# A change to a kernel

A Trainium2 kernel in raw Bass. Each change is traced through the code before it is run; then its result is given, and at the end why.

## The kernel

This version passes the check below. Parts that the changes do not touch are left out, as marked.

~~~python
from contextlib import ExitStack
import numpy as np
import concourse.bass as bass
from concourse import mybir
P = 128
D = 128
SEQS = 16
S = 256
TILES = SEQS * S // P
HEADS = 16
DH = D // HEADS
SLOTS = 4
EPS = 1e-5
E0 = 8
F = 512
FC = F // P
CAP0 = SEQS * S
ROOM0 = CAP0 + S
GROUPS0 = 2 * SEQS + E0 - 1
# ... lines 20 to 25 stand in the diff
U32 = mybir.dt.uint32
ALU = mybir.AluOpType
ACT = mybir.ActivationFunctionType
AX = mybir.AxisListType
# ... lines 30 to 33 left out
class Seq:
    def __init__(self, n, slot, least, turn):
        self.n, self.slot, self.least, self.turn = n, slot, least, turn
    def back(self, k):
        return self.n - (k if isinstance(self.n, int) else min(k, self.least))
def sweep(eng, lags, step, n=SEQS, lead=0):
    def peeled(s):
        step(lambda k: Seq(s - k, (s - k) % SLOTS, s - k, (s - k) // SLOTS) if 0 <= s - k < n else None)
    first = lags - 1 + lead
    full = n - first
    for s in range(first):
        peeled(s)
    with eng.Fori(0, full // SLOTS) as i:
        for c in range(SLOTS):
            s0 = first + c
            step(lambda k: Seq(SLOTS * i + (s0 - k), (s0 - k) % SLOTS, s0 - k,
                               i + (s0 - k) // SLOTS))
    for s in range(first + full // SLOTS * SLOTS, n + lags - 1):
        peeled(s)
# ... lines 53 to 56 left out
        self.res, self.res_sb = slots("res", [P, 2, D]), sem("res_sb" + name)
# ... lines 58 to 64 left out
def wait(eng, sem, n):
    if isinstance(n, int) and n <= 0:
        return
    eng.wait_ge(sem, n)
def wait_apart(eng, sem, n, passed):
    wait(eng, sem, n)
    eng.sem_inc(passed, 1)
def post_norm_stack(nc, x, mats, cols, rows, router0, pack0,
                    w_l3, wo_l3, gate, pack3, out):
    with ExitStack() as ctx:
        def sb(name, shape, dt=F32, at=ctx):
            return at.enter_context(nc.sbuf_tensor(name, shape, dt))
        def sem(name):
            return ctx.enter_context(nc.semaphore(name))
        xg = sb("xg", [P, TILES, D])
# ... lines 80 to 83 left out
        ident = sb("ident", [P, P])
        ident16 = sb("ident16", [P, P], BF16)
        ones = sb("ones", [P, P])
        upto = sb("upto", [P, 2, P])
        hide_k = sb("hide_k", [P, P], BF16)
# ... lines 89 to 101 stand in the diff
        LD = 64
        rw0 = sb("rw0", [P, E0])
        rw3 = sb("rw3", [P, E3])
        wl = sb("wl", [P, 3, LD])
        wo = sb("wo", [P, D])
        iota_e = sb("iota_e", [P, EM])
        iota_g = sb("iota_g", [P, NG])
        base0 = sb("base0", [P, 2, E0])
        base3 = sb("base3", [P, 2, E3])
# ... lines 111 to 117 stand in the diff
        lg = [sb(f"lg{i}", [P, 2, EM]) for i in range(2)]
        top = [sb(f"top{i}", [P, 2, 8]) for i in range(2)]
        topi = [sb(f"topi{i}", [P, 2, 8], U32) for i in range(2)]
# ... lines 121 to 125 left out
        pick = [sb(f"pick{i}", [P, 2, 2, EM]) for i in range(2)]
        pl = [sb(f"pl{i}", [P, 4, 2]) for i in range(2)]
# ... lines 128 to 134 stand in the diff
        run = [sb(f"run{i}", [P, EM]) for i in range(2)]
        with ExitStack() as mem:
# ... lines 137 to 153 left out
        p0 = psum("p0", [P, 512])
# ... lines 155 to 158 left out
        passed = sem("passed")
        consts = sem("consts")
# ... lines 161 to 166 left out
        x_loaded = [sem(f"x_loaded{i}") for i in range(SLOTS)]
        xt_ps = sem("xt_ps")
# ... lines 169 to 198 left out
        CONSTS = 11
        cleared = sem("cleared")
        xr_loaded = [sem(f"xr_loaded{i}") for i in range(SLOTS)]
# ... lines 202 to 210 left out
        def load_x(sp, q, done, normed):
            if normed == "mixed":
                wait_apart(sp, mixed.ln_x, 2 * (q.n + 1), passed)
            else:
                if normed:
                    wait_apart(sp, ln_x, 2 * (normed - SEQS + q.n + 1), passed)
                else:
                    sp.wait_ge(x_first, 16)
# ... lines 219 to 229 stand in the diff
        def norm_stats(dve, q, done, of=None):
            of = of or every
            dve.wait_ge(of.res_sb, done + q.n + 1)
            for t in range(2):
                nc.vector.bn_stats(of.st[q.slot][:, t, :], of.res[q.slot][:, t, :]).then_inc(of.ln_st, 1)
            for t in range(2):
                wait_apart(dve, of.ln_st, 2 * (done + q.n) + 1 + t, passed)
                nc.vector.bn_aggr(of.mv[q.slot][:, t, :], of.st[q.slot][:, t, :]).then_inc(of.ln_mv, 1)
        def norm_rstd(pool, q, done, of=None):
            of = of or every
            wait_apart(pool, of.ln_mv, 2 * (done + q.n + 1), passed)
            nc.gpsimd.tensor_scalar(of.ve[q.slot][:, :, :], of.mv[q.slot][:, :, 1:2], EPS, None,
                                    ALU.add).then_inc(of.ln_ve, 1)
            pool.wait_ge(of.ln_ve, done + q.n + 1)
            nc.gpsimd.tensor_tensor(of.rstd[q.slot][:, :, :], of.ve[q.slot][:, :, :],
                                    half[:, :].unsqueeze(2), ALU.pow).then_inc(of.ln_rs, 1)
# ... lines 246 to 255 left out
        def heads_sync(sp, a, g, n, routed):
            def step(at):
# ... lines 258 to 264 left out
                if (q := at(1)):
# ... lines 266 to 268 left out
                    wait_apart(sp, to_scr, 16 * (a + q.n + 1), passed)
                    wait_apart(sp, ts_ps, 16 * (a + q.back(3)), passed)
                    sp.wait_ge(stack_zero, SLOTS * (2 if a == 0 else 3))
                    for first, n_rows in ((0, 24), (24, 16), (40, 8)):
                        src = scr[q.slot, 0:n_rows // DH, 0].rearrange("t (d h) k -> t d (h k)", h=HEADS)
                        sp.dma_start(qs[q.slot][first:first + n_rows, :, :].rearrange("r h k -> r (h k)"), src).then_inc(stacked[q.slot], 16)
                        src = scr[q.slot, 3 - n_rows // DH, 1].rearrange("(d h) k -> d (h k)", h=HEADS)
                        sp.dma_start(ks[q.slot][first:first + n_rows, :, :].rearrange("r h k -> r (h k)"),
                                     src.unsqueeze(0).to_broadcast([n_rows // DH, DH, HEADS * S])
                                     ).then_inc(stacked[q.slot], 16)
# ... lines 279 to 285 stand in the diff
                b, kt = j // 2, j % 2
                pe.wait_ge(stacked[q.slot], SPLITS * (a // SLOTS + q.turn + 1))
                pe.wait_ge(mrows[q.slot], 32 * (a // SLOTS + q.turn + 1))
# ... lines 289 to 335 left out
            def between(at, j, u):
# ... lines 337 to 371 left out
                if routed and (j, u) == (3, 0) and (q := at(5)):
# ... lines 373 to 376 left out
                    if at(4):
# ... lines 378 to 386 stand in the diff
                        if at(5):
                            pe.wait_ge(xrt_sb, at(5).n + 1)
                        ranks_tensor(pe, q, 0, E0, p0[:, S:S + 2 * E0])
                    if (q := at(5)):
# ... lines 391 to 394 left out
                        if at(4):
                            pe.wait_ge(res_sb, n_of(layer) + at(4).n + 1)
# ... lines 397 to 424 left out
            def step(at):
                for j in range(8):
                    for u in range(2):
                        if (q := at(2) if j >= T0 else at(3)):
                            scores_t(q, (j - T0) % 8, u)
                        if (q := at(1) if j >= M0 else at(2)):
                            scores_m(q, (j - M0) % 8, u)
                        between(at, j, u)
                    if (q := at(2) if j >= V0 else at(3)):
                        times_v(q, (j - V0) % 8)
# ... lines 435 to 579 left out
        def heads_pool(pool, a, n, layer, routed):
# ... lines 581 to 585 left out
            def step(at):
                if (q := at(4)):
# ... lines 588 to 594 stand in the diff
                    nc.gpsimd.tensor_tensor(rem[s][:, :, :], qk[s][:, :, :], parts[s][:, 0, :, :],
# ... lines 596 to 599 left out
                if layer == 0 and (q := at(3)):
# ... lines 601 to 603 left out
                    wait(pool, res_sb, q.back(3))
                    for t in range(2):
                        ins = nc.gpsimd.tensor_tensor(xb[q.slot][:, t:t + 1, :], xg[:, bass.ds(2 * q.n + t, 1), :],
# ... lines 607 to 613 stand in the diff
            kq = [sb(f"kq{i}", [P, 2, S], F32, mem) for i in range(2)]
# ... lines 615 to 660 left out
            def step(at):
                if (q := at(0)):
                    copy_xt(act, q, g)
                at = behind(at, 1)
                if (q := at(1)):
                    s = q.slot % 2
                    act.wait_ge(s1_nb, 2 * q.n + 2)
                    wait(act, y1_ps, q.back(1))
                    for t in range(2):
                        nc.scalar.activation(e1[s][:, t, :], (pt1, pm1)[s][:, t * S:t * S + S], ACT.Exp,
                                             bias=nb1[s][:, t:t + 1], scale=1.0 / D,
                                             accum_out=sum1[s][:, t:t + 1]).then_inc(e1_sb, 1)
                if (q := at(0)):
                    act.wait_ge(kq_ps, q.n + 1)
                    wait(act, s1_ps, q.back(1))
                    for i, b in enumerate(("bq1", "bk1")):
                        nc.scalar.activation(kq[q.slot % 2][:, i, :], p1[:, i * S:i * S + S], ACT.Identity,
                                             bias=col(b)).then_inc(kq_sb, 1)
            sweep(act, 6, step)
        def single_vector(dve, n):
# ... lines 681 to 749 left out
            def step(at):
                if (q := at(0)):
                    copy_xt(act, q, g)
                    act.wait_ge(xt_sb, g + q.n + 1)
                    wait(act, mix_sb, 2 * (a + q.back(1)))
                    for c in range(2):
                        nc.scalar.mul(before[q.slot % 2][:, c, :], xt[q.slot][:, 0:S],
                                      omu[:, 2 * layer - 2 + c:2 * layer - 1 + c]).then_inc(before_sb, 1)
                at = behind(at, 1)
                if (q := at(1)):
                    act.wait_ge(r_ps, a + q.n + 1)
                    nc.scalar.activation(rs[q.slot][:, :, :], p1[:, 0:S].rearrange("p (t d) -> p t d", t=2),
                                         ACT.Sigmoid).then_inc(r_sb, 1)
                    act.wait_ge(k_ps, a + q.n + 1)
                    wait(act, ka_sb, a + q.back(1))
                    nc.scalar.activation(kr[q.slot % 2][:, :], pt0[:, 0:S], ACT.Relu).then_inc(kr_sb, 1)
# ... lines 766 to 790 left out
            def step(at):
                at = behind(at, 1)
                if (q := at(1)):
                    s = q.slot % 2
                    pool.wait_ge(kr_sb, a + q.n + 1)
                    wait(pool, vf_ps, a + q.back(1))
                    nc.gpsimd.tensor_tensor(ka[s][:, :], kr[s][:, :], kr[s][:, :], ALU.mult).then_inc(ka_sb, 1)
                if (q := at(2)):
                    norm_rstd(pool, q, n)
            sweep(pool, 5, step)
        def norm_pool(pool, n, lags, lag):
            def step(at):
                if (q := at(lag)):
                    norm_rstd(pool, q, n)
# ... lines 805 to 901 left out
        def linear_vector(dve, n):
            def step(at):
# ... lines 904 to 941 left out
                if (q := at(2)):
# ... lines 943 to 947 left out
                    last.then_inc(res_sb, 1)
                    norm_stats(dve, q, n)
            sweep(dve, 5, step)
        def load_x_routed(sp, g, n, before, each):
            def step(at):
                if (q := at(0)):
                    wait_apart(sp, scattered[q.slot], before // SLOTS + each * q.turn, passed)
                    load_x(sp, q, g, n)
            sweep(sp, 3, step)
        def load_x_only(sp, lags, g, n):
            def step(at):
# ... lines 959 to 968 stand in the diff
        oh_sb, sel_sb, rank_ps, rank_sb, pick_sb, pl_sb = (sem(s) for s in (
# ... lines 970 to 972 left out
        zeroed = sem("zeroed")
        scattered = [sem(f"scattered{i}") for i in range(SLOTS)]
        def route_tensor(pe, a, g, E, rw):
            def step(at):
                if (q := at(0)):
                    wait(pe, xt_sb, g + q.n)
                    transpose_x(pe, q, g)
                if (q := at(1)):
                    ranks_tensor(pe, q, a, E, pt0)
                if (q := at(0)):
                    pe.wait_ge(xt_sb, g + q.n + 1)
                    wait(pe, lg_sb, a + q.n)
                    for t in range(2):
                        last = pe.matmul(p1[:, t * E:t * E + E], xt[q.slot][:, 1 + t * P:1 + t * P + P], rw[:, :],
                                         start=True, stop=True)
                    last.then_inc(lg_ps, 1)
            sweep(pe, 3, step)
        def route_scalar(act, a, g, E):
            def step(at):
                if (q := at(0)):
                    copy_xt(act, q, g)
                if (q := at(1)):
                    exp_gaps(act, q, a, E)
# ... lines 996 to 1030 left out
        def put(dve, q, a, E, choices, base, bank, part):
# ... lines 1032 to 1036 left out
            of_seq = bass.ds(2 * q.n, 2)
# ... lines 1038 to 1046 left out
            elif choices == 2:
                e2 = sm[s][:, 0, :]
                if part == 2:
# ... lines 1050 to 1052 left out
                    nc.vector.tensor_tensor(gs[s][:, :, 0:E], eg[s][:, :, 0:E], oh[s][:, 1, :, 0:E],
                                            ALU.mult).then_inc(wt_sb, 1)
                elif part == 3:
                    dve.wait_ge(rank_sb, k + 1)
                    for i in range(2):
                        nc.vector.tensor_tensor(pick[s][:, i, :, 0:E], oh[s][:, i, :, 0:E], rank[s][:, :, 0:E],
                                                ALU.mult).then_inc(pick_sb, 1)
                    dve.wait_ge(wt_sb, w0 + 1)
                    nc.vector.tensor_reduce(e2, gs[s][:, :, 0:E], AX.X, ALU.add).then_inc(wt_sb, 1)
                elif part == 4:
                    dve.wait_ge(pick_sb, 2 * (k + 1))
                    nc.vector.tensor_reduce(both, pick[s][:, :, :, 0:E], AX.X, ALU.add).then_inc(pl_sb, 1)
                    dve.wait_ge(wt_sb, w0 + 2)
                    nc.vector.tensor_scalar(sm[s][:, 1, :], e2, 1.0, None, ALU.add).then_inc(wt_sb, 1)
                elif part == 5:
# ... lines 1068 to 1075 stand in the diff
                    dve.wait_ge(wt_sb, w0 + 4)
                    nc.vector.tensor_tensor(weight[:, of_seq, 1:2], e2.unsqueeze(2), weight[:, of_seq, 0:1],
                                            ALU.mult).then_inc(wt_sb, 1)
            else:
                keep, lost, all_e, inv_e = (sm[s][:, i, :] for i in range(4))
                if part == 2:
                    dve.wait_ge(rank_ps, k + 1)
                    nc.vector.tensor_tensor(pick[s][:, 0, :, 0:E], oh[s][:, 0, :, 0:E], r,
                                            ALU.mult).then_inc(rank_sb, 1)
                    nc.vector.tensor_tensor(pick[s][:, 1, :, 0:E], oh[s][:, 0, :, 0:E], base[:, :, :],
                                            ALU.mult).then_inc(pick_sb, 1)
                    dve.wait_ge(eg_sb, k + 1)
                    nc.vector.tensor_reduce(all_e, eg[s][:, :, 0:E], AX.X, ALU.add).then_inc(wt_sb, 1)
                elif part == 3:
                    dve.wait_ge(rank_sb, k + 1)
                    dve.wait_ge(pick_sb, 2 * SEQS + q.n + 1)
                    nc.vector.tensor_reduce(both, pick[s][:, :, :, 0:E], AX.X, ALU.add).then_inc(pl_sb, 1)
                    dve.wait_ge(wt_sb, w0 + 1)
                    nc.vector.reciprocal(inv_e, all_e).then_inc(wt_sb, 1)
                elif part == 4:
                    dve.wait_ge(pl_sb, k + 1)
                    nc.vector.tensor_scalar(keep, pl[s][:, 0, :], float(CAP3), None, ALU.is_le).then_inc(wt_sb, 1)
                    nc.vector.scalar_tensor_tensor(pl[s][:, 2, :], pl[s][:, 0, :], float(CAP3), pl[s][:, 1, :],
                                                   ALU.min, ALU.add).then_inc(wt_sb, 1)
# ... lines 1100 to 1106 stand in the diff
                    dve.wait_ge(wt_sb, w0 + 6)
                    nc.vector.tensor_tensor(pl[s][:, 3, :], lost, keep, ALU.mult).then_inc(wt_sb, 1)
                elif part == 7:
                    dve.wait_ge(wt_sb, w0 + 7)
                    wait(dve, scattered[q.slot], 64 * (SEQS // SLOTS) + 32 * q.turn)
                    nc.vector.tensor_tensor(place[q.slot][:, 0, :], pl[s][:, 3, :], dump[:, of_seq],
                                            ALU.add).then_inc(place_sb, 1)
# ... lines 1114 to 1117 left out
            def step(at):
                for part in range(8):
                    if (q := at(0)):
                        choose(dve, q, a, E, choices, part)
                    if (q := at(1)):
                        put(dve, q, a, E, choices, base, pt0[:, 0:2 * E], part)
            sweep(dve, 3, step)
        def ranks_tensor(pe, q, a, E, bank):
            pe.wait_ge(sel_sb, a + q.n + 1)
            pe.wait_ge(seen_sb, a // SEQS + a + q.n + 1)
# ... lines 1128 to 1134 left out
        def exp_gaps(act, q, a, E):
# ... lines 1136 to 1153 stand in the diff
        up_i = sb("up_i", [P, E0], I32)
        grp_i = sb("grp_i", [P, E0], I32)
        grp = sb("grp", [P, E0])
        cum = sb("cum", [P, E0])
        past = sb("past", [P, NG, E0])
        spent = sb("spent", [P, NG, E0])
        g_e = sb("g_e", [P, NG])
        g_b = sb("g_b", [P, NG])
        g_j = sb("g_j", [P, NG])
# ... lines 1163 to 1173 stand in the diff
        def list_tensor(pe):
            pe.wait_ge(seen_sb, SEQS + 1)
            pe.wait_ge(lg_sb, SEQS)
            pe.matmul(p1[:, 0:E0], ones16[:, :], seen[0][:, 0:E0], start=True, stop=True).then_inc(count_ps, 1)
        def list_vector(dve):
            done = [0]
            def chain(ins):
                done[0] += 1
                ins.then_inc(list_sb, 1)
                dve.wait_ge(list_sb, done[0])
# ... lines 1184 to 1194 left out
            chain(v.tensor_tensor(spent[:, :, :], past[:, :, :], grp[:, :].unsqueeze(1).to_broadcast([P, NG, E0]),
                                  ALU.mult))
            chain(v.tensor_reduce(g_b[:, :], spent[:, :, :], AX.X, ALU.add))
            chain(v.tensor_tensor(g_j[:, :], iota_g[:, :], g_b[:, :], ALU.subtract))
            chain(v.tensor_scalar(g_o[:, :], g_j[:, :], float(S), None, ALU.mult))
            chain(v.scalar_tensor_tensor(g_b[:, :], g_e[:, :], float(ROOM0), g_o[:, :], ALU.mult, ALU.add))
            chain(v.tensor_copy(g_off[:, :], g_b[:, :]))
# ... lines 1202 to 1287 stand in the diff
                                  start=True, stop=True).then_inc(he_ps, 1)
                if (q := at(2)):
                    wait(pe, yt_sb, a + q.n)
# ... lines 1291 to 1295 left out
                if (q := at(3)):
                    pe.wait_ge(yt_sb, a + q.n + 1)
                    wait(pe, ye_sb, a + q.n)
# ... lines 1299 to 1302 left out
        def experts_scalar(act, a, T, n, biased):
            hb = [pt0, pt1, pm0, pm1]
            def step(at):
                if (q := at(1)):
                    wait(act, yt_ps, a + q.back(1))
                    for c in range(FC):
                        act.wait_ge(he_ps, 4 * (a + q.n) + c + 1)
                        nc.scalar.activation(he[q.slot % 2][:, c, 0:T], hb[c][:, 0:T], ACT.Gelu_apprx_tanh,
                                             bias=we[q.slot][:, B1_AT + c:B1_AT + c + 1] if biased else zero_col[:, :]
                                             ).then_inc(he_sb, 1)
# ... lines 1313 to 1323 stand in the diff
                    if biased:
                        nc.vector.tensor_scalar(yt[q.slot % 2][:, 0:T], po0[:, 0:T], we[q.slot][:, B2_AT:B2_AT + 1],
                                                None, ALU.add).then_inc(yt_sb, 1)
                    else:
# ... lines 1328 to 1376 stand in the diff
                            nc.vector.scalar_tensor_tensor(part[q.slot % 2][:, t:t + 1, :], yr[q.slot][:, t, 0:1, :],
                                                           wrow[q.slot][:, t, 0:1], src[:, t:t + 1, :],
                                                           ALU.mult, ALU.add).then_inc(part_sb, 1)
                        dve.wait_ge(part_sb, 2 * (q.n + 1))
                        src = part[q.slot % 2][:, :, :]
                    for t in range(2):
                        last = nc.vector.scalar_tensor_tensor(mixed.res[q.slot][:, t:t + 1, :],
                                                              yr[q.slot][:, t, choices - 1:choices, :],
                                                              wrow[q.slot][:, t, choices - 1:choices],
                                                              src[:, t:t + 1, :], ALU.mult, ALU.add)
                    last.then_inc(mixed.res_sb, 1)
# ... lines 1388 to 1400 stand in the diff
        @block.sync
        def _(sp):
            sp.dma_start(xg[:, 0:2 * FIRST, :], x[0:2 * FIRST].rearrange("t p d -> p t d")).then_inc(x_first, 16)
            sp.dma_start(wm[:, :, :], mats.rearrange("p (m d) -> p m d", d=D)).then_inc(w_in, 16)
            sp.dma_start(cv[:, :], cols).then_inc(w_in, 16)
            sp.dma_start(row1[:, :], rows).then_inc(w_in, 16)
# ... lines 1407 to 1411 left out
            sp.dma_start(xg[:, 2 * FIRST:, :], x[2 * FIRST:].rearrange("t p d -> p t d")).then_inc(x_in, 16)
# ... lines 1413 to 1424 stand in the diff
            load_x_only(sp, 4, 5 * N, 5 * N)
            load_x_routed(sp, 6 * N, 6 * N, 64 * N, 32)
            experts_sync(sp, NG, False)
            store_out(sp, N)
        @block.tensor
        def _(pe):
            pe.wait_ge(w_in, W_IN)
            pe.wait_ge(consts, CONSTS)
# ... lines 1433 to 1457 left out
        def _(dve):
            for i in range(SLOTS):
# ... lines 1460 to 1462 left out
                nc.vector.memset(ks[i][MAX_AT:MAX_AT + 3, :, :].rearrange("p h k -> p (h k)").bitcast(F32),
                                 float(np.uint32(0x3F803F80).view(np.float32))).then_inc(consts_v, 1)
            dve.wait_ge(w_in, W_IN)
            nc.vector.tensor_scalar(omu[:, :], cv[:, COLS.index("mr1"):COLS.index("mr1") + 4], -1.0, 1.0,
                                    ALU.mult, ALU.add).then_inc(consts_v, 1)
# ... lines 1468 to 1474 left out
            count_from_zero()
# ... lines 1476 to 1482 stand in the diff
            linear_vector(dve, 5 * N)
# ... lines 1484 to 1497 stand in the diff
            for t in (upto[:, 0, :], upto16[:, :]):
                g.affine_select(out=t, in_=t, compare_op=ALU.is_ge, fill=0.0, base=0,
                                pattern=[[1, P]], channel_multiplier=-1).then_inc(consts, 1)
            g.affine_select(out=hide_k[:, :], in_=hide_k[:, :], compare_op=ALU.is_ge, fill=HIDE, base=0,
                            pattern=[[1, P]], channel_multiplier=-1).then_inc(consts, 1)
            g.affine_select(out=hide_q[:, :], in_=hide_q[:, :], compare_op=ALU.is_ge, fill=HIDE, base=0,
                            pattern=[[-1, P]], channel_multiplier=1).then_inc(consts, 1)
            ig = {"allow_small_or_imprecise_dtypes": True}
            g.iota(iota_e[:, :], [[1, EM]], base=0, channel_multiplier=0, **ig).then_inc(consts, 1)
            g.iota(iota_g[:, :], [[1, NG]], base=0, channel_multiplier=0, **ig).then_inc(consts, 1)
# ... lines 1508 to 1521 stand in the diff
    import concourse.bacc as _bacc
# ... lines 1523 to 1566 left out
~~~

## The check

Each version is built for the chip and then run in the instruction-level simulator with its race detector on. The run must end, and the outputs must be finite and agree with the reference within bounds. A version can fail by a data race, a semaphore race, a deadlock, NaN or inf, wrong values, a read of memory that it has not written, or a refusal by the build. The simulator fills memory that was never written with NaN and refuses most reads of bytes that still belong to an earlier tile.

## Change 1, to the kernel above

~~~diff
--- before.py
+++ after.py
@@ -20,6 +20,7 @@
 E3 = 16
 CAP3 = 320
 HIDE = -1e30
+RW = D + 4
 F32 = mybir.dt.float32
 BF16 = mybir.dt.bfloat16
 I32 = mybir.dt.int32
@@ -89,13 +90,13 @@
         hide_q = sb("hide_q", [P, P], BF16)
         half = sb("half", [P, 2])
         omu = sb("omu", [P, 4])
-        xs = [sb(f"xs{i}", [P, 2, D]) for i in range(SLOTS)]
+        xs = [sb(f"xs{i}", [P, 2, RW]) for i in range(SLOTS)]
         xt = [sb(f"xt{i}", [P, 1 + S]) for i in range(SLOTS)]
         every = Norm(sb, sem, "")
         mixed = Norm(sb, sem, "_m")
         res, res_sb, ln_x = every.res, every.res_sb, every.ln_x
         zero_col = sb("zero_col", [P, 1])
-        xr = [sb(f"xr{i}", [P, 2, D]) for i in range(SLOTS)]
+        xr = [sb(f"xr{i}", [P, 2, 2, RW]) for i in range(SLOTS)]
         xrt = [sb(f"xrt{i}", [P, S]) for i in range(2)]
         EM = max(E0, E3)
         NG = GROUPS0 + 1
@@ -111,7 +112,7 @@
         dump = sb("dump", [P, TILES])
         upto16 = sb("upto16", [P, P], BF16)
         ones16 = sb("ones16", [P, P], BF16)
-        zt = sb("zt", [P, CAP3])
+        zt = sb("zt", [P, CAP3 * RW // P])
         STACK, MAX_AT = 48, 96
         ks = [sb(f"ks{i}", [MAX_AT + 3, HEADS, S], BF16) for i in range(SLOTS)]
         va = [sb(f"va{i}", [P, 2, HEADS, 32]) for i in range(SLOTS)]
@@ -128,7 +129,6 @@
         gap = [sb(f"gap{i}", [P, 2, EM]) for i in range(2)]
         eg = [sb(f"eg{i}", [P, 2, EM]) for i in range(2)]
         place = [sb(f"place{i}", [P, 2, 2], U32) for i in range(SLOTS)]
-        places = sb("places", [P, TILES, 2], U32)
         weight = sb("weight", [P, TILES, 2])
         sm = [sb(f"sm{i}", [P, 4, 2]) for i in range(2)]
         gs = [sb(f"gs{i}", [P, 2, EM]) for i in range(2)]
@@ -219,11 +219,11 @@
                     if not (isinstance(q.n, int) and q.n < FIRST):
                         sp.wait_ge(x_in, 16)
             wait_apart(sp, xt_ps, done + q.back(3), passed)
-            sp.dma_start(xs[q.slot][:, :, :], xg[:, bass.ds(2 * q.n, 2), :]).then_inc(x_loaded[q.slot], 16)
+            sp.dma_start(xs[q.slot][:, :, 0:D], xg[:, bass.ds(2 * q.n, 2), :]).then_inc(x_loaded[q.slot], 16)
         def transpose_x(pe, q, done):
             pe.wait_ge(x_loaded[q.slot], 16 * (done // SLOTS + q.turn + 1))
-            pe.transpose(p0[:, 0:P], xs[q.slot][:, 0, :], ident[:, :])
-            pe.transpose(p0[:, P:S], xs[q.slot][:, 1, :], ident[:, :]).then_inc(xt_ps, 1)
+            pe.transpose(p0[:, 0:P], xs[q.slot][:, 0, 0:D], ident[:, :])
+            pe.transpose(p0[:, P:S], xs[q.slot][:, 1, 0:D], ident[:, :]).then_inc(xt_ps, 1)
         def copy_xt(act, q, done):
             act.wait_ge(xt_ps, done + q.n + 1)
             nc.scalar.copy(xt[q.slot][:, 1:1 + S], p0[:, 0:S]).then_inc(xt_sb, 1)
@@ -279,7 +279,9 @@
                 if routed and (q := at(5)):
                     wait_apart(sp, ln_x, 2 * (n + q.n + 1), passed)
                     wait_apart(sp, scattered[q.slot], 64 * q.turn, passed)
-                    sp.dma_start(xr[q.slot][:, :, :], xg[:, bass.ds(2 * q.n, 2), :]).then_inc(xr_loaded[q.slot], 16)
+                    for c in range(2):
+                        sp.dma_start(xr[q.slot][:, c, :, 0:D], xg[:, bass.ds(2 * q.n, 2), :]
+                                     ).then_inc(xr_loaded[q.slot], 16)
             sweep(sp, 6, step, lead=SLOTS if routed else 0)
         def heads_tensor(pe, a, g, causal, layer, routed):
             def scores_t(q, j, u):
@@ -378,9 +380,9 @@
                         pe.wait_ge(ont_sb, a + at(4).n + 1)
                     if at(7):
                         pe.wait_ge(rank_sb, at(7).n + 1)
-                    pe.wait_ge(xr_loaded[q.slot], 16 * (q.turn + 1))
-                    for t in range(2):
-                        last = pe.transpose(p0[:, t * P:t * P + P], xr[q.slot][:, t, :], ident[:, :])
+                    pe.wait_ge(xr_loaded[q.slot], 32 * (q.turn + 1))
+                    for t in range(2):
+                        last = pe.transpose(p0[:, t * P:t * P + P], xr[q.slot][:, 0, t, 0:D], ident[:, :])
                     last.then_inc(xrt_ps, 1)
                 if routed and (j, u) == (4, 1):
                     if (q := at(6)):
@@ -588,7 +590,8 @@
                     norm_rstd(pool, q, n)
                 if routed and (q := at(7)):
                     wait_apart(pool, place_sb, q.n + 1, passed)
-                    scatter(pool, q, 0, xr, xs0)
+                    number(pool, q, 0, xr[q.slot][:, :, :, D:D + 1])
+                    scatter(pool, q, 0, xr[q.slot][:, 0], xs0)
                 if (q := at(0)):
                     s = q.slot % 2
                     pool.wait_ge(parts_act, 2 * (a + q.n) + 1)
@@ -607,7 +610,7 @@
                                                       row("bo0").unsqueeze(1), ALU.add)
                     ins.then_inc(xb_sb, 1)
                 if routed and (q := at(7)):
-                    scatter(pool, q, 1, xr, xs0)
+                    scatter(pool, q, 1, xr[q.slot][:, 1], xs0)
             sweep(pool, 8 if routed else 5, step)
         pt0, pt1, pm0, pm1, po0, po1 = (b[:, i, :] for b in (pt, pm, po) for i in range(2))
         with ExitStack() as mem:
@@ -959,10 +962,10 @@
                 if (q := at(0)):
                     load_x(sp, q, g, n)
             sweep(sp, lags, step)
-        xs0 = nc.dram_tensor("sorted0", (E0 * ROOM0 + 8 * S, D), F32).ap()
-        ys0 = nc.dram_tensor("result0", (NG * S, D), F32).ap()
-        xs3 = nc.dram_tensor("sorted3", (E3 * CAP3 + SEQS * S, D), F32).ap()
-        ys3 = nc.dram_tensor("result3", (E3 * CAP3, D), F32).ap()
+        xs0 = nc.dram_tensor("sorted0", (E0 * ROOM0 + 8 * S, RW), F32).ap()
+        yd0 = nc.dram_tensor("result0", (1 + 2 * SEQS * S, D), F32).ap()
+        xs3 = nc.dram_tensor("sorted3", (E3 * CAP3 + SEQS * S, RW), F32).ap()
+        yd3 = nc.dram_tensor("result3", (1 + SEQS * S, D), F32).ap()
         DUMP = E3 * CAP3
         lg_ps, lg_sb, seen_sb, top_sb, topi_sb, topf_sb = (sem(s) for s in (
             "lg_ps", "lg_sb", "seen_sb", "top_sb", "topi_sb", "topf_sb"))
@@ -1068,8 +1071,6 @@
                     dve.wait_ge(pl_sb, k + 1)
                     wait(dve, scattered[q.slot], 64 * q.turn)
                     nc.vector.tensor_copy(place[q.slot][:, :, :], pl[s][:, 0:2, :]).then_inc(place_sb, 1)
-                    nc.vector.tensor_copy(places[:, of_seq, :].rearrange("p t c -> p c t"),
-                                          pl[s][:, 0:2, :]).then_inc(places_sb, 1)
                     dve.wait_ge(wt_sb, w0 + 3)
                     nc.vector.reciprocal(weight[:, of_seq, 0:1], sm[s][:, 1, :].unsqueeze(2)).then_inc(wt_sb, 1)
                 elif part == 6:
@@ -1100,7 +1101,6 @@
                 elif part == 5:
                     dve.wait_ge(wt_sb, w0 + 4)
                     nc.vector.tensor_tensor(lost, pl[s][:, 2, :], dump[:, of_seq], ALU.subtract).then_inc(wt_sb, 1)
-                    nc.vector.tensor_copy(places[:, of_seq, 0:1], pl[s][:, 2, :].unsqueeze(2)).then_inc(places_sb, 1)
                     nc.vector.tensor_tensor(weight[:, of_seq, 0:1], inv_e.unsqueeze(2), keep.unsqueeze(2),
                                             ALU.mult).then_inc(wt_sb, 1)
                 elif part == 6:
@@ -1136,18 +1136,22 @@
             s = q.slot % 2
             act.wait_ge(gap_sb, 2 * (a + q.n + 1))
             nc.scalar.activation(eg[s][:, :, 0:E], gap[s][:, :, 0:E], ACT.Exp).then_inc(eg_sb, 1)
-        def scatter(pool, q, i, rows_of, rows):
+        numbered = sem("numbered")
+        def number(pool, q, a, ids):
+            nc.gpsimd.tensor_scalar(ids, ids, float(SLOTS * S), None, ALU.add).then_inc(numbered, 1)
+            pool.wait_ge(numbered, a + q.n + 1)
+        def scatter(pool, q, i, tile, rows):
             for t in range(2):
                 pool.indirect_dma_start(
                     out=rows, out_offset=bass.IndirectOffsetOnAxis(ap=place[q.slot][:, i, t:t + 1], axis=0),
-                    in_=rows_of[q.slot][:, t, :], in_offset=None).then_inc(scattered[q.slot], 16)
-        sel2_sb, places_sb = sem("sel2_sb"), sem("places_sb")
-        def route_pool(pool, a, choices, rows):
+                    in_=tile[:, t, :], in_offset=None).then_inc(scattered[q.slot], 16)
+        sel2_sb = sem("sel2_sb")
+        def route_pool(pool, a, rows):
             def step(at):
                 if (q := at(2)):
                     wait_apart(pool, place_sb, a + q.n + 1, passed)
-                    for i in range(choices):
-                        scatter(pool, q, i, xs, rows)
+                    number(pool, q, a, xs[q.slot][:, :, D:D + 1])
+                    scatter(pool, q, 0, xs[q.slot], rows)
             sweep(pool, 3, step)
         count_f = sb("count_f", [P, E0])
         count_i = sb("count_i", [P, E0], I32)
@@ -1163,11 +1167,6 @@
         g_o = sb("g_o", [P, NG])
         g_exp = sb("g_exp", [P, NG], I32)
         g_off = sb("g_off", [P, NG], I32)
-        delta = sb("delta", [P, E0])
-        ends = sb("ends", [P, E0])
-        place_f = sb("place_f", [P, 2 * TILES])
-        shift = sb("shift", [P, 2 * TILES, E0])
-        moved = sb("moved", [P, 2 * TILES])
         count_ps, list_sb = sem("count_ps"), sem("list_sb")
         tails = sem("tails")
         LIST = 16
@@ -1202,86 +1201,69 @@
             chain(v.tensor_scalar(g_j[:, :], g_e[:, :], float(E0 - 1), None, ALU.min))
             chain(v.tensor_copy(g_exp[:, :], g_j[:, :]))
             assert done[0] == LIST
-            chain(v.tensor_scalar(delta[:, :], grp[:, :], float(S), -float(ROOM0), ALU.mult, ALU.add))
-            chain(v.tensor_scalar(ends[:, :], iota_e[:, 0:E0], float(ROOM0), float(ROOM0), ALU.mult, ALU.add))
-            flat = places[:, :, :].rearrange("p t c -> p (t c)")
-            wide = [P, 2 * TILES, E0]
-            chain(v.tensor_copy(place_f[:, :], flat))
-            chain(v.tensor_tensor(shift[:, :, :], ends[:, :].unsqueeze(1).to_broadcast(wide),
-                                  place_f[:, :].unsqueeze(2).to_broadcast(wide), ALU.is_le))
-            chain(v.tensor_tensor(shift[:, :, :], shift[:, :, :], delta[:, :].unsqueeze(1).to_broadcast(wide), ALU.mult))
-            chain(v.tensor_reduce(moved[:, :], shift[:, :, :], AX.X, ALU.add))
-            chain(v.tensor_tensor(flat, place_f[:, :], moved[:, :], ALU.add))
         def list_sync(sp):
             sp.wait_ge(list_sb, 1)
             for e in range(E0):
                 c = sp.value_load(count_i[0:1, e:e + 1], min_val=0, max_val=CAP0)
                 sp.dma_start(xs0[bass.ds(c + e * ROOM0, S), :].rearrange("(p r) d -> p (r d)", p=P),
-                             zt[:, 0:2 * D]).then_inc(tails, 16)
+                             zt[:, 0:2 * RW]).then_inc(tails, 16)
         W2_AT, B1_AT, B2_AT = F, F + FC * D, F + FC * D + FC
         we = [sb(f"we{i}", [P, B2_AT + 1]) for i in range(SLOTS)]
-        xe = [sb(f"xe{i}", [P, 4, D]) for i in range(SLOTS)]
+        xe = [sb(f"xe{i}", [P, 4, RW]) for i in range(SLOTS)]
+        to_row = [sb(f"to_row{i}", [P, 4], U32) for i in range(SLOTS)]
+        to_row_sb = sem("to_row_sb")
         xet = [sb(f"xet{i}", [P, CAP3]) for i in range(2)]
         he = [sb(f"he{i}", [P, FC, CAP3]) for i in range(2)]
         yt = [sb(f"yt{i}", [P, CAP3]) for i in range(2)]
         ye = [sb(f"ye{i}", [P, 4, D]) for i in range(SLOTS)]
         xet_ps, xet_sb, he_ps, he_sb, yt_ps, yt_sb, ye_ps, ye_sb = (sem(s) for s in (
             "xet_ps", "xet_sb", "he_ps", "he_sb", "yt_ps", "yt_sb", "ye_ps", "ye_sb"))
-        rows_in_sb = [sem(f"rows_in_sb{i}") for i in range(SLOTS)]
-        weights_in = [sem(f"weights_in{i}") for i in range(SLOTS)]
+        grp_in = [sem(f"grp_in{i}") for i in range(SLOTS)]
         grp_out = [sem(f"grp_out{i}") for i in range(SLOTS)]
+        IN = 16 * 2
         def pieces(T):
             k = next(k for k in range(1, T) if T % k == 0 and T // k <= P)
             return k, T // k
         def experts_sync(sp, a, first):
+            if first:
+                sp.wait_ge(tails, 16 * E0)
+                sp.wait_ge(zeroed, 16)
+                sp.wait_ge(list_sb, LIST)
+                for s in scattered:
+                    sp.wait_ge(s, 64 * SEQS // SLOTS)
+            else:
+                for s in scattered:
+                    sp.wait_ge(s, (64 + 32) * SEQS // SLOTS)
+                sp.wait_ge(zeroed, 32)
             T = S if first else CAP3
             k, m = pieces(T)
-            rows_in, rows_out = (xs0, ys0) if first else (xs3, ys3)
+            rows_in = xs0 if first else xs3
             packed, width = (pack0, B2_AT + 1) if first else (pack3, B1_AT)
-            def load_weights(slot, e):
-                sp.dma_start(we[slot][:, 0:width], packed[bass.ds(e, 1)].rearrange("e p w -> p (e w)")
-                             ).then_inc(weights_in[slot], 16)
-            if first:
-                sp.wait_ge(list_sb, LIST)
-            else:
-                for i in range(SLOTS):
-                    load_weights(i, i)
-            for s in scattered:
-                sp.wait_ge(s, 64 * SEQS // SLOTS if first else (64 + 32) * SEQS // SLOTS)
-            if first:
-                sp.wait_ge(tails, 16 * E0)
-            sp.wait_ge(zeroed, 16 if first else 32)
             def step(at):
                 if (q := at(0)):
                     if first:
+                        e = sp.value_load(g_exp[0:1, bass.ds(q.n, 1)], min_val=0, max_val=E0 - 1)
                         r = sp.value_load(g_off[0:1, bass.ds(q.n, 1)], min_val=0, max_val=E0 * ROOM0 + 7 * S)
                     else:
-                        r = q.n * CAP3
-                    wait_apart(sp, xet_ps, a + q.back(3), passed)
+                        e, r = q.n, q.n * CAP3
+                    wait_apart(sp, yt_sb, a + q.back(3), passed)
                     sp.dma_start(xe[q.slot][0:m, 0:k, :], rows_in[bass.ds(r, T), :].rearrange("(p t) d -> p t d", t=k)
-                                 ).then_inc(rows_in_sb[q.slot], 16)
-                if (q := at(1)) and (first or not (isinstance(q.n, int) and q.n < SLOTS)):
-                    e = sp.value_load(g_exp[0:1, bass.ds(q.n, 1)], min_val=0, max_val=E0 - 1) if first else q.n
-                    wait_apart(sp, yt_sb, a + q.back(3), passed)
-                    load_weights(q.slot, e)
-                if (q := at(6)):
-                    wait_apart(sp, ye_sb, a + q.n + 1, passed)
-                    sp.dma_start(rows_out[bass.ds(q.n * T, T), :].rearrange("(p t) d -> p t d", t=k),
-                                 ye[q.slot][0:m, 0:k, :]).then_inc(grp_out[q.slot], 16)
-            sweep(sp, 7, step, NG if first else E3, lead=0 if first else SLOTS - 1)
+                                 ).then_inc(grp_in[q.slot], 16)
+                    sp.dma_start(we[q.slot][:, 0:width], packed[bass.ds(e, 1)].rearrange("e p w -> p (e w)")
+                                 ).then_inc(grp_in[q.slot], 16)
+            sweep(sp, 1, step, NG if first else E3, lead=SLOTS)
         def experts_tensor(pe, a, T, n):
             hb = [pt0, pt1, pm0, pm1]
             k, m = pieces(T)
             def step(at):
                 if (q := at(0)):
                     wait(pe, xet_sb, a + q.n)
-                    pe.wait_ge(rows_in_sb[q.slot], 16 * (a // SLOTS + q.turn + 1))
+                    pe.wait_ge(grp_in[q.slot], IN * (a // SLOTS + q.turn + 1))
                     for i in range(k):
-                        last = pe.transpose(p0[:, i * m:i * m + m], xe[q.slot][0:m, i, :], ident[0:m, 0:m])
+                        last = pe.transpose(p0[:, i * m:i * m + m], xe[q.slot][0:m, i, 0:D], ident[0:m, 0:m])
                     last.then_inc(xet_ps, 1)
                 if (q := at(1)):
                     pe.wait_ge(xet_sb, a + q.n + 1)
-                    pe.wait_ge(weights_in[q.slot], 16 * (a // SLOTS + q.turn + 1))
                     for c in range(FC):
                         wait(pe, he_sb, 4 * (a + q.back(1)) + c + 1)
                         pe.matmul(hb[c][:, 0:T], we[q.slot][:, c * P:c * P + P], xet[q.slot % 2][:, 0:T],
@@ -1313,11 +1295,15 @@
             sweep(act, 4, step, n)
         def experts_vector(dve, a, T, n, biased):
             k, m = pieces(T)
+            outs = 0 if a == 0 else OUTS0
             def step(at):
                 if (q := at(0)):
                     dve.wait_ge(xet_ps, a + q.n + 1)
                     wait(dve, he_ps, 4 * (a + q.back(1)))
                     nc.vector.tensor_copy(xet[q.slot % 2][:, 0:T], p0[:, 0:T]).then_inc(xet_sb, 1)
+                    wait(dve, grp_out[q.slot], outs + 16 * k * q.turn)
+                    nc.vector.tensor_copy(to_row[q.slot][0:m, 0:k].unsqueeze(2), xe[q.slot][0:m, 0:k, D:D + 1]
+                                          ).then_inc(to_row_sb, 1)
                 if (q := at(2)):
                     dve.wait_ge(yt_ps, a + q.n + 1)
                     wait(dve, ye_ps, a + q.back(1))
@@ -1328,49 +1314,62 @@
                         nc.vector.tensor_copy(yt[q.slot % 2][:, 0:T], po0[:, 0:T]).then_inc(yt_sb, 1)
                 if (q := at(3)):
                     dve.wait_ge(ye_ps, a + q.n + 1)
-                    wait(dve, grp_out[q.slot], 16 * (a // SLOTS + q.turn))
+                    wait(dve, grp_out[q.slot], outs + 16 * k * q.turn)
                     nc.vector.tensor_copy(ye[q.slot][0:m, 0:k, :],
                                           po1[0:m, 0:k * D].rearrange("p (t d) -> p t d", t=k)).then_inc(ye_sb, 1)
             sweep(dve, 4, step, n, lead=0 if a else SLOTS)
-        at_row = [sb(f"at_row{i}", [P, 2, 2], U32) for i in range(SLOTS)]
         wrow = [sb(f"wrow{i}", [P, 2, 2]) for i in range(SLOTS)]
         yr = [sb(f"yr{i}", [P, 2, 2, D]) for i in range(SLOTS)]
         part = [sb(f"part{i}", [P, 2, D]) for i in range(2)]
-        row_at, wrow_sb, part_sb = (sem(s) for s in ("row_at", "wrow_sb", "part_sb"))
+        wrow_sb, part_sb = sem("wrow_sb"), sem("part_sb")
         gathered = [sem(f"gathered{i}") for i in range(SLOTS)]
-        def gather_pool(pool, a, choices, rows, outs_done, then=None):
+        OUTS0 = 16 * 2 * NG // SLOTS
+        OUTS3 = 16 * 4 * E3 // SLOTS
+        def experts_pool(pool, a, T, n, rows):
+            k, m = pieces(T)
+            if a:
+                pool.wait_ge(zeroed, 48)
+            def step(at):
+                if (q := at(3)):
+                    pool.wait_ge(to_row_sb, a + q.n + 1)
+                    wait_apart(pool, ye_sb, a + q.n + 1, passed)
+                    for i in range(k):
+                        pool.indirect_dma_start(
+                            out=rows, out_offset=bass.IndirectOffsetOnAxis(ap=to_row[q.slot][0:m, i:i + 1], axis=0),
+                            in_=ye[q.slot][0:m, i, :], in_offset=None).then_inc(grp_out[q.slot], 16)
+            sweep(pool, 4, step, n, lead=0 if a else SLOTS)
+        def combine_sync(sp, a, choices, rows, outs_done, lags, then):
             for s in grp_out:
-                pool.wait_ge(s, outs_done // SLOTS)
+                sp.wait_ge(s, outs_done)
+            def step(at):
+                if (q := at(0)):
+                    wait_apart(sp, mixed.res_sb, a + q.back(3), passed)
+                    for c in range(choices):
+                        sp.dma_start(yr[q.slot][:, :, c, :],
+                                     rows[bass.ds(1 + c * SEQS * S + q.n * S, S), :].rearrange("(t p) d -> p t d", p=P)
+                                     ).then_inc(gathered[q.slot], 16)
+                then(at)
+            sweep(sp, lags, step)
+        def combine_pool(pool, a, then=None):
             def step(at):
                 if then:
                     then(behind(at, 6))
                 if (q := at(3)):
                     norm_rstd(pool, q, a, mixed)
-                if (q := at(1)):
-                    pool.wait_ge(row_at, a + q.n + 1)
-                    wait_apart(pool, mixed.res_sb, a + q.back(3), passed)
-                    for t in range(2):
-                        for i in range(choices):
-                            pool.indirect_dma_start(
-                                out=yr[q.slot][:, t, i, :], out_offset=None, in_=rows,
-                                in_offset=bass.IndirectOffsetOnAxis(ap=at_row[q.slot][:, t, i:i + 1], axis=0)
-                            ).then_inc(gathered[q.slot], 16)
             sweep(pool, 12 if then else 5, step)
-        def gather_vector(dve, a, choices, got, then=None):
+        def combine_vector(dve, a, choices, got, then=None):
             def step(at):
                 if then:
                     then(behind(at, 6))
                 if (q := at(4)):
                     norm_apply(dve, q, a, mixed)
                 if (q := at(0)):
-                    wait(dve, gathered[q.slot], got // SLOTS + 32 * choices * q.turn)
-                    nc.vector.tensor_copy(at_row[q.slot][:, :, 0:choices],
-                                          places[:, bass.ds(2 * q.n, 2), 0:choices]).then_inc(row_at, 1)
+                    wait(dve, mixed.res_sb, a + q.back(3))
                     nc.vector.tensor_copy(wrow[q.slot][:, :, 0:choices],
                                           weight[:, bass.ds(2 * q.n, 2), 0:choices]).then_inc(wrow_sb, 1)
                 if (q := at(2)):
                     dve.wait_ge(wrow_sb, a + q.n + 1)
-                    dve.wait_ge(gathered[q.slot], got // SLOTS + 32 * choices * (q.turn + 1))
+                    dve.wait_ge(gathered[q.slot], got // SLOTS + 16 * choices * (q.turn + 1))
                     src = xg[:, bass.ds(2 * q.n, 2), :]
                     if choices == 2:
                         for t in range(2):
@@ -1388,13 +1387,18 @@
                     norm_stats(dve, q, a, mixed)
             sweep(dve, 12 if then else 5, step)
         def store_out(sp, n):
-            def step(at):
-                if (q := at(4)):
+            def then(at):
+                if (q := at(6)):
                     sp.wait_ge(mixed.ln_x, 2 * (n + q.n + 1))
                     sp.dma_start(out[bass.ds(2 * q.n, 2)].rearrange("t p d -> p t d"),
                                  xg[:, bass.ds(2 * q.n, 2), :]).then_inc(out_done, 16)
-            sweep(sp, 5, step)
+            combine_sync(sp, n, 1, yd3, OUTS0 + OUTS3, 7, then)
             sp.wait_ge(out_done, 16 * SEQS)
+        def load_x_combined(sp, g):
+            def then(at):
+                if (q := at(4)):
+                    load_x(sp, q, g, "mixed")
+            combine_sync(sp, 0, 2, yd0, OUTS0, 5, then)
         N = SEQS
         CONSTS_V = 4 * SLOTS + 1
         block = ctx.enter_context(nc.Block())
@@ -1413,12 +1417,14 @@
             heads_sync(sp, 0, 0, 0, True)
             sp.wait_ge(consts, CONSTS)
             sp.dma_start(xs0[E0 * ROOM0:E0 * ROOM0 + 8 * S, :].rearrange("(e p r) d -> p e (r d)", p=P, e=8),
-                         zt[:, 0:2 * D].unsqueeze(1).to_broadcast([P, 8, 2 * D])).then_inc(zeroed, 16)
+                         zt[:, 0:2 * RW].unsqueeze(1).to_broadcast([P, 8, 2 * RW])).then_inc(zeroed, 16)
             list_sync(sp)
             experts_sync(sp, 0, True)
             sp.dma_start(xs3[0:E3 * CAP3, :].rearrange("n d -> (n d)").rearrange("(e p k) -> p e k", p=P, e=E3),
-                         zt[:, :].unsqueeze(1).to_broadcast([P, E3, CAP3])).then_inc(zeroed, 16)
-            load_x_only(sp, 4, N, "mixed")
+                         zt[:, :].unsqueeze(1).to_broadcast([P, E3, CAP3 * RW // P])).then_inc(zeroed, 16)
+            sp.dma_start(yd3[1:1 + SEQS * S, :].rearrange("n d -> (n d)").rearrange("(e p k) -> p e k", p=P, e=SEQS),
+                         zt[:, 0:2 * D].unsqueeze(1).to_broadcast([P, SEQS, 2 * D])).then_inc(zeroed, 16)
+            load_x_combined(sp, N)
             load_x_only(sp, 4, 2 * N, 2 * N)
             heads_sync(sp, N, 3 * N, 3 * N, False)
             load_x_only(sp, 4, 4 * N, 4 * N)
@@ -1476,7 +1482,7 @@
             heads_vector(dve, 0, 0, False, 0, True)
             list_vector(dve)
             experts_vector(dve, 0, S, NG, True)
-            gather_vector(dve, 0, 2, 0, then=single_vector(dve, N))
+            combine_vector(dve, 0, 2, 0, then=single_vector(dve, N))
             mixing_vector(dve, 0, 2 * N, 2 * N, 1)
             heads_vector(dve, N, 3 * N, True, 2, False)
             mixing_vector(dve, N, 4 * N, 4 * N, 2)
@@ -1484,14 +1490,15 @@
             dve.wait_ge(wt_sb, 5 * N)
             route_vector(dve, N, E3, 1, base3)
             experts_vector(dve, NG, CAP3, E3, False)
-            gather_vector(dve, N, 1, 64 * N)
+            combine_vector(dve, N, 1, 32 * N)
         @block.gpsimd
         def _(pool):
             g = nc.gpsimd
             for t, v in ((ident, 0.0), (ones, 1.0), (upto, 1.0), (hide_k, 0.0), (hide_q, 0.0), (half, -0.5),
                          (zt, 0.0), (zero_col, 0.0), (ones16, 1.0), (upto16, 1.0), (ident16, 0.0)):
                 g.memset(t[tuple([slice(None)] * len(t.shape))], v).then_inc(cleared, 1)
-            pool.wait_ge(cleared, 11)
+            CLEARED = 11
+            pool.wait_ge(cleared, CLEARED)
             for t in (ident, ident16):
                 g.affine_select(out=t[:, :], in_=t[:, :], compare_op=ALU.not_equal, fill=1.0, base=0,
                                 pattern=[[-1, P]], channel_multiplier=1).then_inc(consts, 1)
@@ -1508,14 +1515,26 @@
             g.iota(dump[:, :], [[P, TILES]], base=DUMP, channel_multiplier=1, **ig).then_inc(consts, 1)
             g.iota(base0[:, :, :], [[0, 2], [ROOM0, E0]], base=-1, channel_multiplier=0, **ig).then_inc(consts, 1)
             g.iota(base3[:, :, :], [[0, 2], [CAP3, E3]], base=-1, channel_multiplier=0, **ig).then_inc(consts, 1)
+            for i in range(SLOTS):
+                g.memset(xr[i][:, :, :, D:], 0.0).then_inc(cleared, 1)
+                g.memset(xs[i][:, :, D:], 0.0).then_inc(cleared, 1)
+            pool.wait_ge(cleared, CLEARED + 2 * SLOTS)
+            for i in range(SLOTS):
+                g.iota(xr[i][:, :, :, D:D + 1], [[SEQS * S, 2], [P, 2], [0, 1]], base=1 + (i - SLOTS) * S,
+                       channel_multiplier=1, **ig).then_inc(consts, 1)
+                g.iota(xs[i][:, :, D:D + 1], [[P, 2], [0, 1]], base=1 + (i - SLOTS) * S,
+                       channel_multiplier=1, **ig).then_inc(consts, 1)
+            pool.wait_ge(consts, CONSTS + 2 * SLOTS)
             heads_pool(pool, 0, 0, 0, True)
-            gather_pool(pool, 0, 2, ys0, 16 * NG, then=lambda at: (q := at(4)) and norm_rstd(pool, q, N))
+            experts_pool(pool, 0, S, NG, yd0)
+            combine_pool(pool, 0, then=lambda at: (q := at(4)) and norm_rstd(pool, q, N))
             mixing_pool(pool, 0, 2 * N)
             heads_pool(pool, N, 3 * N, 2, False)
             mixing_pool(pool, N, 4 * N)
             norm_pool(pool, 5 * N, 5, 3)
-            route_pool(pool, N, 1, xs3)
-            gather_pool(pool, N, 1, ys3, 16 * (NG + E3))
+            route_pool(pool, N, xs3)
+            experts_pool(pool, NG, CAP3, E3, yd3)
+            combine_pool(pool, N)
 _INS = ["x", "mats", "cols", "rows", "router0", "pack0", "w_l3", "wo_l3", "gate", "pack3"]
 def kernel(**inputs):
     import numpy as _np
~~~

### Trace

1. Hunks in order.
 - `RW = D + 4` = 132. `xs` becomes [P,2,132], `xr` [P,2,2,132], `zt` [P,330]; `places` goes.
 - `load_x` and `transpose_x` use columns 0:D. `xr` is loaded twice per sequence, and its wait becomes 32 per turn.
 - `heads_pool` gains `number` (semaphore `numbered`) and scatters `xr[:, 0]` and `xr[:, 1]`.
 - DRAM: `xs0` and `xs3` widen; `yd0` and `yd3` replace `ys0` and `ys3`.
 - The list loses five chained ops, and `places_sb` goes.
 - `experts_sync` merges `rows_in_sb` and `weights_in` into `grp_in` (IN=32). The result store moves to `experts_pool`, an indirect scatter by `to_row`.
 - The gathers become `combine_sync`, `combine_pool` and `combine_vector`.
 - `zeroed` gets a third DMA, for `yd3`. `xr` and `xs` pads get memsets and iotas; `cleared` and `consts` grow by 8 each.

2. Do the pads start right? `cleared` is 11, then 8 memsets, and `CLEARED + 2 * SLOTS` = 19. `consts`: 2+2+2+2+3 = 11, then 8 iotas, 19. Pool issues all of them in FIFO order, so PE's wait at 11 meets the first eleven. The iotas follow the memsets behind `pool.wait_ge(cleared, CLEARED + 2 * SLOTS)`. This closes.

3. Are the row numbers right? Slot i starts at 1+(i-4)*256, and `number` adds 1024 per turn. Sequence 0 gives 1+t*128+p; sequence 5 (slot 1, turn 1) gives -767+2048 = 1281 = 1+5*256; sequence 15 starts at 3841. Choice 1 adds 4096. The largest row is 8192 and `yd0` has 8193 rows. `xs` is numbered only in `route_pool`, with `numbered` going on from a=16. Its loads touch only 0:D, so the numbers survive.

4. Can `number` overwrite what an old scatter still reads? Pool first waits `place_sb, q.n + 1`; DVE writes that place after `wait(dve, scattered[q.slot], 64 * q.turn)`. At sequence 4 that is 64 = 2 choices × 2 tiles × 16, all of sequence 0. In layer 3 it is 256+32*turn. The scatter follows `pool.wait_ge(numbered, a + q.n + 1)`. Closed by these lines.

5. Is the second copy of `xr` loaded before its scatter? PE waits `32 * (q.turn + 1)`, both DMAs, before the transposes; place comes through PE's rank and DVE. It is ordered transitively.

6. Shapes of the zeroing. Tails: 256*132/128 = 264 = 2*RW. The `xs0` end: 8*256 rows, r=2, 264. `xs3`: 5120*132/(16*128) = 330, the width of `zt`. `yd3[1:]`: 4096*128/(16*128) = 256 = 2*D. All agree.

7. Expert input slots. Group 4 waits `yt_sb` ≥ 1 before it reloads slot 0. `yt` of group 0 comes after both matmuls using `we[0]`, after GELU's bias read, and after the earlier DVE `to_row` copy. PE waits 32, both DMAs; in layer 3, 32*(10+turn+1). The sweep gives 4 peeled groups and 9×4, 40 in all; for E3, 4 and 3×4. Closed.

8. Expert output counts. S gives k=2, m=128; CAP3 gives k=4, m=80. OUTS0 = 16*2*40/4 = 320 per slot, OUTS3 = 256. DVE waits `outs + 16 * k * q.turn` before it rewrites `to_row` or `ye`; Pool waits `to_row_sb` before the next scatter on that semaphore. At group 4 this is 32 in slot 0, full.

9. Can the padding rows harm? Zero rows carry number 0, so they scatter to row 0 of `yd0` or `yd3`; `combine_sync` reads from row 1. The Trainium skill's DMA page warns that repeated indices in one scatter keep only one writer; nobody reads that row, so values are safe. But two scatters in flight can both write row 0 without a wait between them. Whether the detector follows indirect rows that finely is not shown; this stays a possible data race.

10. Combine. SP waits all `grp_out`, then loads `yr` behind `mixed.res_sb`, `a + q.back(3)`. Layer 0 adds 32 per sequence, 128 per slot; `got // SLOTS` = 512/4 = 128 for layer 3. In the pipeline, SP step s loads x for s-4 after `ln_x` and `yr` for s after `res_sb` of s-4, and DVE consumes `yr` two steps later. No cycle appears.

11. The removed waits: `places_sb` has no printed waiter. Lines 1184 to 1194 are left out and settle nothing here. Space: `xr` +4352, `xs` +128, `xe` +256, `zt` +40 and `to_row` +64, against about 2944 removed, so growth is near 1.9 KB. The total cannot be formed.

12. `zeroed`. SP waits 16 in `experts_sync(sp, 0, True)`, so the first DMA is closed. Then the `xs3` DMA and the `yd3` DMA go out back to back, each `.then_inc(zeroed, 16)`, with no wait between. Final value 48. `experts_pool` waits 48, the full sum. But layer 3's `experts_sync` still has `sp.wait_ge(zeroed, 32)`, formerly the final count. Can the third DMA satisfy it? Both DMAs run over the same 16 engines; the Trainium skill's DMA page says that two in-flight DMAs sharing a semaphore can let a wait pass before the earlier one has landed, and that completion is not FIFO per issuing engine. So 16 plus any 16 of the 32 meets it.

13. Does another line order the third increment against that wait? The `zeroed, 48` wait sits in Pool's `experts_pool(pool, NG, ...)`, after `route_pool`. SP's wait at 32 depends on `scattered`, which `route_pool` raises before the 48 wait. The printed SP lines between issue and wait concern x, heads and scatters. Left-out waits might add an order. In time the DMAs finish long before, yet whether an order fixes which increments made 32 stays open here.

14. Weighing. Values, counts and slots close. The riskiest new access is the repeated row 0; the clearest suspect is the intermediate wait of 32 on a semaphore with two DMAs issued back to back, which by count different increments can meet. A detector reasoning by order might report that as a semaphore race. One judging only by the observed late wait would let it go. The forecast is a semaphore race, with real room for a pass.

Verdict before the run: it fails with a semaphore race (chance of passing: 42 in 100).

### Result

The version failed with a data race.

~~~text
RaceCondition: Single-core race (core 0)
WRITE(result0) without proper synchronization with prior op WRITE(result0) that updates grp_out0 to 48, but this WRITE only waited on grp_out0 >= 32. Both are SDMA packets (numbered per (queue, engine) ring, over the whole run, in the order their producers registered them): prior is packets on SWDGE queue 0 (qPoolDynamic) engines 0,1,2,3,4,5,6,7,8,9,10,11,12,13,14,15 (#72 on engine 0); current is packets on SWDGE queue 0 (qPoolDynamic) engines 0,1,2,3,4,5,6,7,8,9,10,11,12,13,14,15 (#73 on engine 0): the two DMAs spray these bytes over their engines differently (or the simulator does not know w [cut]
Prior Instruction I-18939 :  PL DMACopy out=[dt.float32@result0_set:[[128, 8193], [1, 128]]] in=[dt.float32@ye0_set:[[512, 128], [1, 128]], dt.uint32@to_row0_set:[[4, 128], [1, 1]], R[Pool_last_index_18937]] queue=qPoolDynamic mode=Copy oob_is_err=True cce_op=AluOpType.bypass single_packet=False ant_dge_precooked=False  update:S[grp_out0]+=16
Current Instruction I-18942 :  PL DMACopy out=[dt.float32@result0_set:[[128, 8193], [1, 128]]] in=[dt.float32@ye0_set+128:[[512, 128], [1, 128]], dt.uint32@to_row0_set+1:[[4, 128], [1, 1]], R[Pool_last_index_18940]] queue=qPoolDynamic mode=Copy oob_is_err=True cce_op=AluOpType.bypass single_packet=False ant_dge_precooked=False  update:S[grp_out0]+=16
~~~

## Trying a fix

Step 9: scatters #72 and #73 are group 4's pair; I-18942 waited only `grp_out0 >= 32`, not I-18939's 48, and both write row 0. Padding needs distinct rows across four slots. Step 12's `zeroed` needs a separate semaphore for `yd3`. The message is cut.

~~~diff
--- before.py
+++ after.py
@@ -22,4 +22,5 @@
 HIDE = -1e30
 RW = D + 4
+PADS = SLOTS * 4 * P
 F32 = mybir.dt.float32
 BF16 = mybir.dt.bfloat16
@@ -964,7 +965,7 @@
             sweep(sp, lags, step)
         xs0 = nc.dram_tensor("sorted0", (E0 * ROOM0 + 8 * S, RW), F32).ap()
-        yd0 = nc.dram_tensor("result0", (1 + 2 * SEQS * S, D), F32).ap()
+        yd0 = nc.dram_tensor("result0", (PADS + 2 * SEQS * S, D), F32).ap()
         xs3 = nc.dram_tensor("sorted3", (E3 * CAP3 + SEQS * S, RW), F32).ap()
-        yd3 = nc.dram_tensor("result3", (1 + SEQS * S, D), F32).ap()
+        yd3 = nc.dram_tensor("result3", (PADS + SEQS * S, D), F32).ap()
         DUMP = E3 * CAP3
         lg_ps, lg_sb, seen_sb, top_sb, topi_sb, topf_sb = (sem(s) for s in (
@@ -975,4 +976,5 @@
             "gap_sb", "eg_sb", "wt_sb", "place_sb"))
         zeroed = sem("zeroed")
+        yd3_zeroed = sem("yd3_zeroed")
         scattered = [sem(f"scattered{i}") for i in range(SLOTS)]
         def route_tensor(pe, a, g, E, rw):
@@ -1212,4 +1214,5 @@
         xe = [sb(f"xe{i}", [P, 4, RW]) for i in range(SLOTS)]
         to_row = [sb(f"to_row{i}", [P, 4], U32) for i in range(SLOTS)]
+        pad_row = sb("pad_row", [P, SLOTS, 4])
         to_row_sb = sem("to_row_sb")
         xet = [sb(f"xet{i}", [P, CAP3]) for i in range(2)]
@@ -1303,6 +1306,7 @@
                     nc.vector.tensor_copy(xet[q.slot % 2][:, 0:T], p0[:, 0:T]).then_inc(xet_sb, 1)
                     wait(dve, grp_out[q.slot], outs + 16 * k * q.turn)
-                    nc.vector.tensor_copy(to_row[q.slot][0:m, 0:k].unsqueeze(2), xe[q.slot][0:m, 0:k, D:D + 1]
-                                          ).then_inc(to_row_sb, 1)
+                    nc.vector.tensor_tensor(to_row[q.slot][0:m, 0:k].unsqueeze(2), xe[q.slot][0:m, 0:k, D:D + 1],
+                                            pad_row[0:m, q.slot, 0:k].unsqueeze(2), ALU.max
+                                            ).then_inc(to_row_sb, 1)
                 if (q := at(2)):
                     dve.wait_ge(yt_ps, a + q.n + 1)
@@ -1329,5 +1333,5 @@
             k, m = pieces(T)
             if a:
-                pool.wait_ge(zeroed, 48)
+                pool.wait_ge(yd3_zeroed, 16)
             def step(at):
                 if (q := at(3)):
@@ -1347,5 +1351,5 @@
                     for c in range(choices):
                         sp.dma_start(yr[q.slot][:, :, c, :],
-                                     rows[bass.ds(1 + c * SEQS * S + q.n * S, S), :].rearrange("(t p) d -> p t d", p=P)
+                                     rows[bass.ds(PADS + c * SEQS * S + q.n * S, S), :].rearrange("(t p) d -> p t d", p=P)
                                      ).then_inc(gathered[q.slot], 16)
                 then(at)
@@ -1423,6 +1427,6 @@
             sp.dma_start(xs3[0:E3 * CAP3, :].rearrange("n d -> (n d)").rearrange("(e p k) -> p e k", p=P, e=E3),
                          zt[:, :].unsqueeze(1).to_broadcast([P, E3, CAP3 * RW // P])).then_inc(zeroed, 16)
-            sp.dma_start(yd3[1:1 + SEQS * S, :].rearrange("n d -> (n d)").rearrange("(e p k) -> p e k", p=P, e=SEQS),
-                         zt[:, 0:2 * D].unsqueeze(1).to_broadcast([P, SEQS, 2 * D])).then_inc(zeroed, 16)
+            sp.dma_start(yd3[PADS:PADS + SEQS * S, :].rearrange("n d -> (n d)").rearrange("(e p k) -> p e k", p=P, e=SEQS),
+                         zt[:, 0:2 * D].unsqueeze(1).to_broadcast([P, SEQS, 2 * D])).then_inc(yd3_zeroed, 16)
             load_x_combined(sp, N)
             load_x_only(sp, 4, 2 * N, 2 * N)
@@ -1521,9 +1525,10 @@
             pool.wait_ge(cleared, CLEARED + 2 * SLOTS)
             for i in range(SLOTS):
-                g.iota(xr[i][:, :, :, D:D + 1], [[SEQS * S, 2], [P, 2], [0, 1]], base=1 + (i - SLOTS) * S,
+                g.iota(xr[i][:, :, :, D:D + 1], [[SEQS * S, 2], [P, 2], [0, 1]], base=PADS + (i - SLOTS) * S,
                        channel_multiplier=1, **ig).then_inc(consts, 1)
-                g.iota(xs[i][:, :, D:D + 1], [[P, 2], [0, 1]], base=1 + (i - SLOTS) * S,
+                g.iota(xs[i][:, :, D:D + 1], [[P, 2], [0, 1]], base=PADS + (i - SLOTS) * S,
                        channel_multiplier=1, **ig).then_inc(consts, 1)
-            pool.wait_ge(consts, CONSTS + 2 * SLOTS)
+            g.iota(pad_row[:, :, :], [[4 * P, SLOTS], [P, 4]], base=0, channel_multiplier=1, **ig).then_inc(consts, 1)
+            pool.wait_ge(consts, CONSTS + 2 * SLOTS + 1)
             heads_pool(pool, 0, 0, 0, True)
             experts_pool(pool, 0, S, NG, yd0)
~~~

Real rows now start at 2048, and the maximum with `pad_row` sends each zero number to its own row below that, distinct by slot, piece and partition. Slot reuse is ordered by `grp_out`. `zeroed` ends at 32 again. The new tile costs 64 bytes per partition and its iota one count in `consts`. The remaining risks are a left-out reader of that count, the space total, and a fault in the later layers that the first run never reached; a pass is likelier. Chance of passing: 73 in 100.

The patched version read memory that it had not written, or went out of bounds.

~~~text
RuntimeError: Attempt to read data for sbuf tensor pad_row (id: 252) accessed memory that's potentially conflicting with
  - qs3 (line 78, 
~~~

### A second try, on top of the first

The first fault's cure is not yet tested: the run stopped on a fault of the patch itself. The message, cut after `qs3 (line 78,`, says that a read of `pad_row` touched memory that conflicts with `qs3`. The patch allocated `pad_row` beside `to_row`, after the printed `with ExitStack() as mem:`. The heads read `qs`; likely those tiles belong to that scope, whose space later tiles take again. The other tiles there are written after the heads' work, but the iota fills `pad_row` before `heads_pool(pool, 0, 0, 0, True)`, and `experts_vector` reads it after the layer-0 heads have used those bytes. A repair can give `pad_row` bytes of its own from the iota to the last expert group. Allocating it beside `zt`, before that scope opens, does so.

~~~diff
--- before.py
+++ after.py
@@ -115,4 +115,5 @@
         ones16 = sb("ones16", [P, P], BF16)
         zt = sb("zt", [P, CAP3 * RW // P])
+        pad_row = sb("pad_row", [P, SLOTS, 4])
         STACK, MAX_AT = 48, 96
         ks = [sb(f"ks{i}", [MAX_AT + 3, HEADS, S], BF16) for i in range(SLOTS)]
@@ -1214,5 +1215,4 @@
         xe = [sb(f"xe{i}", [P, 4, RW]) for i in range(SLOTS)]
         to_row = [sb(f"to_row{i}", [P, 4], U32) for i in range(SLOTS)]
-        pad_row = sb("pad_row", [P, SLOTS, 4])
         to_row_sb = sem("to_row_sb")
         xet = [sb(f"xet{i}", [P, CAP3]) for i in range(2)]
~~~

Allocated beside `zt`, `pad_row` keeps its 64 bytes per partition through every layer, as `xs` and `xr` keep their row numbers, so the iota's values reach the experts. DVE reads them behind Pool's wait on `consts`. The distinct padding rows and `yd3_zeroed` stay as patched and now get their test. Risks are the peak of the heads' scope, which grows by 64 bytes, and faults of layer 3 or the combine that no run has reached. A pass is still likelier. Chance of passing: 77 in 100.

The patched version passed the check.

The pass shows that distinct padding rows cure the race and that `pad_row` beside `zt` keeps its bytes; the patched version was not run on a chip. The rows add no wait, so the scatters still overlap, at the price of 2047 more DRAM rows per result. `yd3_zeroed` was not tested alone: "needs a separate semaphore" is too strong, since a wait for 48 would serve the printed wait. "Padding needs distinct rows" is too strong as well: waiting for each scatter's full count before the next one is issued would also order the writes. The message names `result0`, not the row; row 0 follows from the zero numbers, and the pass with distinct padding rows bears it out. Where `qs` is allocated was a guess at left-out lines.

## Why change 1 failed

The rule is on the Trainium skill's DMA page: the writes of two DMAs on one queue are not ordered, and only the full semaphore count shows that the data has landed. Before the change `rows_out[bass.ds(q.n * T, T), :]` gave each group rows of its own.

`combine_sync` reads from row 1 in the failing version, so no value on a chip depends on row 0: only the checker objects.

The second fault's rule: a tile filled only once, early, must own its bytes until its last read.

The trace in hindsight. Step 9 reached the pair, "two scatters in flight can both write row 0 without a wait between them", then shelved it as unknown detector behaviour. The printed loop `for i in range(k)` and step 8's own figure of 32 at group 4 already left a write-write overlap with no ordering wait. The check names a data race as a failure, and the run shows that it reports this one although nobody reads the bytes.

Step 9 also did not place the padding: with k = 2 the "(p t) d -> p t d" layout puts a tail of two or more rows in both columns of one group.

Steps 12 to 14 ranked `sp.wait_ge(zeroed, 32)` first. By count alone increments of both DMAs can meet it, but the failing run stopped earlier, and the patched version moves the third increment to `yd3_zeroed`, so neither shows whether the check would have objected. Step 14 called the repeated row "the riskiest new access" yet forecast the other.

Step 1 miscounts the list: the diff removes seven `chain(...)` ops after `assert done[0] == LIST`, not five, which does not bear on the fault. The numbers of steps 3 and 8, on which the case turns, hold.

To carry over. When an indirect scatter takes its row numbers from data with padding, list the rows the padding names: if two scatters without a completion wait between them can name the same row, that is a data race for the checker even when the row is never read.
